# A change to a kernel

A Trainium2 kernel in raw Bass. Each change is traced through the code before it is run; then its result is given, and at the end why.

## The inputs

From the reference program:

~~~python
kernel_name = 'mk_vit_tower_d1_tok_img512_r4_4118a8'
~~~

The reference program's inputs, by name, type and shape:

~~~text
x: float32 [64, 3, 176, 208]
L0_tok_W: float32 [128, 768]
L0_tok_b: float32 [128]
L0_tok_cls_token: float32 [1, 1, 128]
L0_tok_pos_emb: float32 [1, 144, 1]
L0_attn_Wq: float32 [128, 128]
L0_attn_Wk: float32 [128, 128]
L0_attn_Wv: float32 [128, 128]
L0_attn_Wb: float32 [8, 128]
L0_attn_mixing: float32 [8, 128]
L0_attn_Wd: float32 [128, 128]
L0_attn_bd: float32 [128]
L0_ffn_gate_w: float32 [16, 128]
L0_ffn_expert_bias: float32 [16]
L0_ffn_shared_gate_up: float32 [256, 128]
L0_ffn_shared_down: float32 [128, 128]
L0_ffn_expert_gate_up: float32 [16, 256, 128]
L0_ffn_expert_down: float32 [16, 128, 128]
~~~

## The kernel

This version passes the check below. Parts that the changes do not touch are left out, as marked.

~~~python
from contextlib import ExitStack
import concourse.bass as bass
from concourse import mybir
F32 = mybir.dt.float32
F32R = mybir.dt.float32r
I32 = mybir.dt.int32
ALU = mybir.AluOpType
ACT = mybir.ActivationFunctionType
AX = mybir.AxisListType
D = 128
B = 64
NP = 143
L = NP + 1
T = B * L
PK = 6
IMG_LOAD = 2
H = 8
DH = D // H
PAIR = 2 * L
PAIRS = B // 2
HL = H * L
QT = HL // 128
SC = L // 2
TC = 512
TILES = T // TC
E = 16
NE = E + 1
TOPK = 3
EPS = 1e-5
LOWEST = -3.0e38
XN = 4
XC = 384
XT = XN * XC
XSTEPS = T // XT
def after(eng, sem, n):
    if not isinstance(n, int) or n > 0:
        eng.wait_ge(sem, n)
def norm_stage(nc, name, resid, xn, centre, mean_col, select, eye, eps, loads=()):
    N = 3
    Q = N * TC // 128
    STEPS = TILES // N
    with ExitStack() as ctx:
        def sb(what, shape, dt=F32):
            return ctx.enter_context(nc.sbuf_tensor(f"{name}_{what}", shape, dt))
        def sem(what):
            return ctx.enter_context(nc.semaphore(f"{name}_{what}"))
# ... lines 47 to 50 left out
        inv = sb("inv", [128, 128])
        inv_rows = sb("inv_rows", [128, 128])
        cen_ps = ctx.enter_context(nc.psum_tensor(f"{name}_cen_ps", [D, N, TC], F32))
        inv_ps = ctx.enter_context(nc.psum_tensor(f"{name}_inv_ps", [D, N, TC], F32))
        var_ps = ctx.enter_context(nc.psum_tensor(f"{name}_var_ps", [128, 512], F32))
        turn_ps = ctx.enter_context(nc.psum_tensor(f"{name}_turn_ps", [128, 512], F32))
        x_high, x_split, centred, squared = sem("x_high"), sem("x_split"), sem("centred"), sem("squared")
        var_ready, std_ready, inv_ready = sem("var_ready"), sem("std_ready"), sem("inv_ready")
        loaded = sem("loaded")
        turned, rows_ready, spread, normed = sem("turned"), sem("rows_ready"), sem("spread"), sem("normed")
        block = ctx.enter_context(nc.Block())
        def steps(eng, step):
            for i in range(2):
                step(i, i, False)
            with eng.Fori(1, STEPS // 2 - 1) as i:
                step(i * 2, 0, False)
                step(i * 2 + 1, 1, False)
            for i in range(STEPS - 2, STEPS):
                step(i, i % 2, i == STEPS - 1)
        @block.tensor
        def _(pe):
            def centring(i, k):
                pe.wait_ge(x_split, i * N + k + 1)
                after(pe, squared, (i - 1) * N + k + 1)
                pe.matmul(cen_ps[:, k, :], centre[:, :], x_hi[:, k, :], start=True, stop=False)
                pe.matmul(cen_ps[:, k, :], centre[:, :], x_lo[:, k, :], start=False, stop=True).then_inc(centred, 1)
            def step(i, par, last):
                after(pe, std_ready, i)
                for k in range(N):
                    pe.wait_ge(squared, i * N + k + 1)
                    for q in range(4 * k, 4 * k + 4):
                        mm = pe.matmul(var_ps[:, q:q + 1], sq[:, k, bass.ts(q % 4, 128)], mean_col[:, :],
                                       start=True, stop=True, skip_group_check=True)
                mm.then_inc(var_ready, 1)
                if not last:
                    centring(i + 1, 0)
                    centring(i + 1, 1)
                pe.wait_ge(inv_ready, i + 1)
                pe.transpose(turn_ps[:, 0:128], inv[:, :], eye[:, :]).then_inc(turned, 1)
                if not last:
                    centring(i + 1, 2)
                pe.wait_ge(rows_ready, i + 1)
                for k in range(N):
                    after(pe, normed, (i - 1) * N + k + 1)
                    for q in range(4 * k, 4 * k + 4):
                        mm = pe.matmul(inv_ps[:, k, bass.ts(q % 4, 128)], select[:, q, :], inv_rows[:, :],
                                       start=True, stop=True, skip_group_check=True)
                    mm.then_inc(spread, 1)
            for k in range(N):
                centring(0, k)
            steps(pe, step)
        @block.scalar
        def _(act):
            def step(i, par, last):
                for k in range(N):
                    act.wait_ge(centred, i * N + k + 1)
                    after(act, var_ready, i)
                    act.activation(sq[:, k, :], cen_ps[:, k, :], ACT.Square)
                    after(act, normed, (i - 2) * N + k + 1)
                    act.activation(cen[:, par, k, :], cen_ps[:, k, :], ACT.Copy).then_inc(squared, 1)
                act.wait_ge(var_ready, i + 1)
                after(act, inv_ready, i)
                act.activation(std[:, :], var_ps[:, 0:Q], ACT.Sqrt, bias=eps[:, 0:1]).then_inc(std_ready, 1)
            steps(act, step)
        @block.sync
        def _(sp):
            for dst, src in loads:
                sp.dma_start(dst, src).then_inc(loaded, 16)
            if loads:
                sp.wait_ge(loaded, 16 * len(loads))
        @block.gpsimd
        def _(pool):
            def low_parts(i):
                for k in range(N):
                    pool.wait_ge(x_high, i * N + k + 1)
                    pool.tensor_tensor(x_lo[:, k, :], resid[:, bass.ds(i * (N * TC) + k * TC, TC)],
                                       x_hi[:, k, :].bitcast(F32), ALU.subtract).then_inc(x_split, 1)
            low_parts(0)
            with pool.Fori(1, STEPS) as i:
                low_parts(i)
        @block.vector
        def _(dve):
            def high_parts(i):
                for k in range(N):
                    after(dve, centred, (i - 1) * N + k + 1)
                    dve.tensor_scalar(x_hi[:, k, :], resid[:, bass.ds(i * (N * TC) + k * TC, TC)], 1.0, None,
                                      ALU.mult).then_inc(x_high, 1)
            def step(i, par, last):
                dve.wait_ge(std_ready, i + 1)
                after(dve, turned, i)
                dve.reciprocal(inv[:, 0:Q], std[:, :]).then_inc(inv_ready, 1)
                dve.wait_ge(turned, i + 1)
                after(dve, spread, i * N)
                dve.tensor_copy(inv_rows[:, :], turn_ps[:, 0:128]).then_inc(rows_ready, 1)
                if not isinstance(i, int) or i < STEPS - 2:
                    high_parts(i + 2)
                for k in range(N):
                    dve.wait_ge(spread, i * N + k + 1)
                    dve.tensor_tensor(xn[:, bass.ds(i * (N * TC) + k * TC, TC)], cen[:, par, k, :],
                                      inv_ps[:, k, :], ALU.mult).then_inc(normed, 1)
            dve.memset(inv[:, Q:128], 0.0)
            high_parts(0)
            high_parts(1)
            steps(dve, step)
def tower(nc, xp, w_tok, cols, pos, wq, wk, wv_t, wd_t, gate_t, ebias, egu_t, ed_t, ident, centring, powers, out):
    LC = IMG_LOAD * NP
    outer = ExitStack()
    with outer:
        def sb(name, shape, dt=F32):
            return outer.enter_context(nc.sbuf_tensor(name, shape, dt))
        resid = sb("resid", [D, T])
        xn = sb("xn", [D, T])
        gu_hi = sb("gu_hi", [D, NE, 2 * D], F32R)
        gu_lo = sb("gu_lo", [D, NE, 2 * D], F32R)
        b_hi = sb("b_hi", [D, H, D], F32R)
        b_lo = sb("b_lo", [D, H, D], F32R)
        centre = sb("centre", [D, D], F32R)
        select = sb("select", [D, 12, D])
        mean_col = sb("mean_col", [D, 1])
        ones = sb("ones", [D, D])
        eps = sb("eps", [D, 1])
        eye = sb("eye", [D, D])
        wv_sb = sb("wv_sb", [D, D])
        wd_sb = sb("wd_sb", [D, D])
        gw_sb = sb("gw_sb", [D, E])
        eb_sb = sb("eb_sb", [128, E])
# ... lines 177 to 180 left out
        gates_dram = nc.dram_tensor("gates_dram", (XSTEPS, E, XT), F32, kind="Internal").ap()
        with ExitStack() as ctx:
            def sb2(name, shape, dt=F32):
                return ctx.enter_context(nc.sbuf_tensor(name, shape, dt))
            def sem(name):
                return ctx.enter_context(nc.semaphore(name))
# ... lines 187 to 193 left out
            emb_ps = ctx.enter_context(nc.psum_tensor("emb_ps", [D, 4, 512], F32))
            b_ps = ctx.enter_context(nc.psum_tensor("b_ps", [D, 2, 512], F32))
# ... lines 196 to 208 left out
            LOADS = B // IMG_LOAD
            @block.sync
            def _(sp):
                sp.dma_start(wt_sb[:, :, :], w_tok.rearrange("k p d -> p k d")).then_inc(wt_in, 16)
                sp.dma_start(col_sb[:, :], cols).then_inc(pos_in, 16)
                sp.dma_start(posb[:, :], pos.partition_broadcast(D)).then_inc(pos_in, 16)
                def load(i):
                    for s in range(4):
                        after(sp, mm_done, (i - 1) * 4 + s + 1)
                        sp.dma_start(patches[:, s, :, :],
                                     xp[bass.ds(i * 4 + s, 1)].rearrange("o p k n -> (o p) k n")).then_inc(load_in[s], 16)
                load(0)
                with sp.Fori(1, LOADS // 4) as i:
                    load(i)
            @block.scalar
            def _(act):
                act.dma_start(wq_sb[:, :], wq).then_inc(attn_in, 16)
                act.dma_start(wk_sb[:, :], wk).then_inc(attn_in, 16)
                act.dma_start(wv_sb[:, :], wv_t).then_inc(rest_in, 16)
                act.dma_start(wd_sb[:, :], wd_t).then_inc(rest_in, 16)
                act.dma_start(gw_sb[:, :], gate_t).then_inc(rest_in, 16)
                act.dma_start(eye[:, :], ident).then_inc(rest_in, 16)
                act.dma_start(centre_raw[:, :], centring).then_inc(rest_in, 16)
                act.dma_start(eb_sb[:, :], ebias.partition_broadcast(128)).then_inc(rest_in, 16)
                act.dma_start(pow_sb[:, :], powers).then_inc(rest_in, 16)
                for h in range(0, H, 4):
                    act.wait_ge(b_ready, h // 4 + 1)
                    act.activation(b_hi[:, h:h + 4, :], b_ps[:, h // 4, :].rearrange("p (a b) -> p a b", a=4),
                                   ACT.Copy).then_inc(b_high, 1)
                act.wait_ge(rest_in, 16 * 7)
                act.activation(centre[:, :], centre_raw[:, :], ACT.Copy)
                for q in range(12):
                    act.activation(select[:, q, :], eye[:, q:q + 1].broadcast_to([D, D]), ACT.Copy)
            @block.gpsimd
            def _(pool):
                pool.memset(mean_col[:, :], 1.0 / D)
                pool.memset(ones[:, :], 1.0)
                pool.memset(eps[:, :], EPS)
            @block.tensor
            def _(pe):
                for h in range(H):
                    pe.wait_ge(wkm_ready, h + 1)
                    mm = pe.matmul(b_ps[:, h // 4, bass.ts(h % 4, D)], wq_sb[:, :], wkm[:, h, :],
                                   start=True, stop=True, skip_group_check=True)
                    if h % 4 == 3:
                        mm.then_inc(b_ready, 1)
                pe.wait_ge(wt_in, 16)
                def step(i):
                    for s in range(4):
                        pe.wait_ge(load_in[s], i * 16 + 16)
                        after(pe, stored, (i - 1) * 4 + s + 1)
                        for k in range(PK):
                            mm = pe.matmul(emb_ps[:, s, 0:LC], wt_sb[:, k, :], patches[:, s, k, :],
                                           start=(k == 0), stop=(k == PK - 1))
                        mm.then_inc(mm_done, 1)
                step(0)
                with pe.Fori(1, LOADS // 4) as i:
                    step(i)
# ... lines 267 to 290 left out
        with ExitStack() as ctx:
            def sb3(name, shape, dt=F32):
                return ctx.enter_context(nc.sbuf_tensor(name, shape, dt))
            def sem(name):
                return ctx.enter_context(nc.semaphore(name))
# ... lines 296 to 306 left out
            ps = ctx.enter_context(nc.psum_tensor("attn_ps", [128, 8, 512], F32))
# ... lines 308 to 328 left out
            ORDER = [("s", 0, 0), ("s", 0, 1), ("s", 0, 2), ("y", 0), ("s", 1, 0), ("y", 1), ("y", 2), ("s", 1, 1),
# ... lines 330 to 332 left out
            Y_BY_VECTOR = [0, 1, 2, 3, 4, 6]
            ADD_AT = (0, 1)
            INVERT_AFTER = [("t", 0, 1), ("t", 0, 3)]
            T_BY_VECTOR = [(0, 0), (0, 1), (0, 3), (0, 5), (1, 1), (1, 3), (1, 5)]
# ... lines 337 to 356 left out
            def _(pool):
                def one_round(j, par):
                    if has(j, 0, PAIRS - 2):
                        low_part(j + 1)
                    if has(j, 0, PAIRS - 1):
                        for m in range(2):
                            pool.wait_ge(inv_ready, j * 2 + m + 1)
                            pool.tensor_tensor(probs[:, par, m, :, :], probs[:, par, m, :, :],
                                               inv_sum[:, par, m, :].unsqueeze(2).broadcast_to([128, QT, L]),
                                               ALU.mult).then_inc(probs_ready, 1)
                def low_part(j):
                    pool.wait_ge(x_high, j + 1)
                    pool.tensor_tensor(x_lo[:, :], x_st[:, :], x_hi[:, :].bitcast(F32),
                                       ALU.subtract).then_inc(split_done, 1)
                low_part(0)
                rounds(pool, one_round)
# ... lines 373 to 488 left out
            def _(dve):
                def copy_x(j):
                    src = xn[:, bass.ds(j * PAIR, PAIR)]
                    dve.tensor_scalar(x_st[:, :], src, 1.0, None, ALU.mult)
                    dve.tensor_scalar(x_hi[:, :], src, 1.0, None, ALU.mult).then_inc(x_high, 1)
                def store_v(j, par):
                    values = ps[0:SC, 6, :].rearrange("s (q j o c) -> s q j o c", q=4, j=4, o=2)
# ... lines 496 to 498 left out
                def add_output(j):
                    dve.wait_ge(o_ready, j + 1)
                    cols_ = resid[:, bass.ds(j * PAIR, PAIR)]
                    dve.scalar_tensor_tensor(cols_, ps[:, 7, 0:PAIR], col_sb[:, 2:3], cols_,
                                             ALU.add, ALU.add).then_inc(added, 1)
                def invert(j, par, m):
                    dve.wait_ge(exp_done, j * 2 + m + 1)
                    dve.reciprocal(inv_sum[:, par, m, :], row_sum[:, par, m, :]).then_inc(inv_ready, 1)
                def one_round(j, par):
                    if has(j, 0, PAIRS - 1):
# ... lines 509 to 514 left out
                    for what, *arg in ORDER:
                        if what == "s" and has(j, 0, PAIRS - 1):
# ... lines 517 to 520 left out
                            dve.tensor_reduce(neg_max[:, par, m, 3 * g:3 * g + 3],
                                              ps[:, 3 * m + g, 0:3 * L].rearrange("p (a l) -> p a l", a=3),
                                              AX.X, ALU.max, negate=True).then_inc(max_ready, 1)
                        store(dve, j, par, True, what, *arg)
                        if (what, *arg) in INVERT_AFTER and has(j, 0, PAIRS - 1):
# ... lines 526 to 534 left out
        down_hi = sb("down_hi", [D, NE, D], F32R)
        down_lo = sb("down_lo", [D, NE, D], F32R)
        raw = ExitStack()
        gu_raw = raw.enter_context(nc.sbuf_tensor("gu_raw", [D, NE, 2 * D], F32))
        down_raw = raw.enter_context(nc.sbuf_tensor("down_raw", [D, NE, D], F32))
        norm_stage(nc, "norm2", resid, xn, centre, mean_col, select, eye, eps,
                   [(gu_raw[:, :, :], egu_t), (down_raw[:, :, :], ed_t)])
        with ExitStack() as ctx:
            def sb4(name, shape, dt=F32):
                return ctx.enter_context(nc.sbuf_tensor(name, shape, dt))
            def sem(name):
                return ctx.enter_context(nc.semaphore(name))
            N = 3
            Q = N * TC // 128
            W = E + 8
            note = sb4("note", [D, 1])
            x_copy = sb4("x_copy", [D, N, TC])
# ... lines 552 to 557 left out
            counts = sb4("counts", [1, XSTEPS * Q * E])
            taken = sb4("taken", [1, XSTEPS, E])
# ... lines 560 to 567 left out
            tok_ps = ctx.enter_context(nc.psum_tensor("tok_ps", [128, 512], F32))
            gate_ps = ctx.enter_context(nc.psum_tensor("gate_ps", [E, N, TC], F32))
            count_ps = ctx.enter_context(nc.psum_tensor("count_ps", [128, 512], F32))
            count_ready = sem("count_ready")
            weights_high = sem("weights_high")
            x_copied = sem("x_copied")
            x_used = sem("x_used")
            aff_ready = sem("aff_ready")
            dve_step = sem("dve_step")
            gate_ready = sem("gate_ready")
            gate_turned = sem("gate_turned")
            gate_stored = sem("gate_stored")
            gate_out = sem("gate_out")
            counted = sem("counted")
            flagged = sem("flagged")
            block = ctx.enter_context(nc.Block())
            STEPS = TILES // N
            @block.tensor
            def _(pe):
                def logits(i):
                    after(pe, aff_ready, i)
                    for k in range(N):
                        pe.wait_ge(x_copied, i * N + k + 1)
                        for j in range(4):
                            mm = pe.matmul(tok_ps[:, bass.ts(4 * k + j, E)], x_copy[:, k, bass.ts(j, 128)], gw_sb[:, :],
                                           start=True, stop=True, skip_group_check=True)
                        mm.then_inc(x_used, 1)
                def turn_gates(i):
                    pe.wait_ge(gate_ready, i + 1)
                    pe.matmul(count_ps[0:1, 0:Q * E], ones[:, 0:1], chosen[:, :, :].rearrange("p q e -> p (q e)"),
                              start=True, stop=True).then_inc(count_ready, 1)
                    for k in range(N):
                        after(pe, gate_stored, (i - 1) * N + k + 1)
                        for j in range(4):
                            mm = pe.transpose(gate_ps[:, k, bass.ts(j, 128)], gate[:, 4 * k + j, :], eye[:, :])
                        mm.then_inc(gate_turned, 1)
                logits(0)
                logits(1)
                turn_gates(0)
                with pe.Fori(1, STEPS - 1) as i:
                    logits(i + 1)
                    turn_gates(i)
                turn_gates(STEPS - 1)
            @block.scalar
            def _(act):
                def affinities(i):
                    act.wait_ge(x_used, i * N + N)
                    after(act, gate_ready, i)
                    act.activation(aff[:, :, :], tok_ps[:, 0:Q * E].rearrange("p (q e) -> p q e", e=E),
                                   ACT.Sigmoid).then_inc(aff_ready, 1)
                def store_gates(i):
                    after(act, gate_out, i * 16)
                    for k in range(N):
                        act.wait_ge(gate_turned, i * N + k + 1)
                        act.activation(gate_t_sb[:, k, :], gate_ps[:, k, :], ACT.Identity).then_inc(gate_stored, 1)
                def copy_x(i):
                    after(act, x_used, i * N)
                    act.activation(note[:, :], eps[:, :], ACT.Copy)
                    for k in range(N):
                        act.activation(x_copy[:, k, :], xn[:, bass.ds(i * (N * TC) + k * TC, TC)],
                                       ACT.Copy).then_inc(x_copied, 1)
                copy_x(0)
                affinities(0)
                copy_x(1)
                affinities(1)
                copy_x(2)
                store_gates(0)
                with act.Fori(1, STEPS - 2) as i:
                    affinities(i + 1)
                    copy_x(i + 2)
                    store_gates(i)
                affinities(STEPS - 1)
                store_gates(STEPS - 2)
                store_gates(STEPS - 1)
            @block.gpsimd
            def _(pool):
                for e in range(NE):
                    pool.wait_ge(weights_high, e + 1)
                    pool.tensor_tensor(gu_lo[:, e, :], gu_raw[:, e, :], gu_hi[:, e, :].bitcast(F32), ALU.subtract)
                    pool.tensor_tensor(down_lo[:, e, :], down_raw[:, e, :], down_hi[:, e, :].bitcast(F32),
                                       ALU.subtract)
            @block.vector
            def _(dve):
                dve.memset(score[:, :, :], LOWEST)
                dve.memset(wanted[:, :, :], LOWEST).then_inc(dve_step, 1)
                for e in range(NE):
                    dve.tensor_scalar(gu_hi[:, e, :], gu_raw[:, e, :], 1.0, None, ALU.mult)
                    dve.tensor_scalar(down_hi[:, e, :], down_raw[:, e, :], 1.0, None,
                                      ALU.mult).then_inc(weights_high, 1)
                dve.wait_ge(dve_step, 1)
                CH = 8
                def keep_counts(i):
                    dve.wait_ge(count_ready, i + 1)
                    dve.tensor_scalar(counts[:, bass.ds(i * (Q * E), Q * E)],
                                      count_ps[0:1, 0:Q * E], 1.0, None, ALU.mult).then_inc(counted, 1)
                def step(i):
                    base = i * CH + 1
                    dve.wait_ge(aff_ready, i + 1)
                    dve.tensor_tensor(score[:, :, 0:E], aff[:, :, :],
                                      eb_sb[:, :].unsqueeze(1).broadcast_to([128, Q, E]), ALU.add).then_inc(dve_step, 1)
                    dve.wait_ge(dve_step, base + 1)
                    dve.memset(total_eps[:, :], 0.0)
                    for q in range(Q):
                        a = dve.max(top[:, q, :], score[:, q, 0:E])
                    a.then_inc(dve_step, 1)
                    dve.wait_ge(dve_step, base + 2)
                    dve.tensor_copy(wanted[:, :, 0:TOPK], top[:, :, 0:TOPK]).then_inc(dve_step, 1)
                    dve.wait_ge(dve_step, base + 3)
                    dve.memset(inv[:, :], 0.0)
                    for q in range(Q):
                        a = dve.match_replace(left[:, q, :], wanted[:, q, :], score[:, q, :], LOWEST)
                    a.then_inc(dve_step, 1)
                    if not isinstance(i, int) or i > 0:
                        keep_counts(i - 1)
                    dve.wait_ge(dve_step, base + 4)
                    dve.tensor_scalar(chosen[:, :, :], left[:, :, 0:E], LOWEST, None, ALU.is_le)
                    dve.scalar_tensor_tensor(picked[:, :, :], left[:, :, 0:E], LOWEST, aff[:, :, :],
                                             ALU.is_le, ALU.mult).then_inc(dve_step, 1)
                    dve.wait_ge(dve_step, base + 5)
                    dve.tensor_reduce(total[:, :], picked[:, :, :], AX.X, ALU.add).then_inc(dve_step, 1)
                    dve.wait_ge(dve_step, base + 6)
                    dve.tensor_scalar(total_eps[:, :], total[:, :], 1e-9, None, ALU.add).then_inc(dve_step, 1)
                    dve.wait_ge(dve_step, base + 7)
                    dve.reciprocal(inv[:, :], total_eps[:, :]).then_inc(dve_step, 1)
                    dve.wait_ge(dve_step, base + 8)
                    after(dve, gate_turned, i * N)
                    dve.tensor_tensor(gate[:, :, :], picked[:, :, :],
                                      inv[:, :].unsqueeze(2).broadcast_to([128, Q, E]), ALU.mult).then_inc(gate_ready, 1)
                step(0)
                with dve.Fori(1, STEPS) as i:
                    step(i)
                keep_counts(STEPS - 1)
                dve.wait_ge(counted, STEPS)
                dve.tensor_reduce(taken[:, :, :], counts[:, :].rearrange("o (s q e) -> o s e q", q=Q, e=E),
                                  AX.X, ALU.add).then_inc(flagged, 1)
                dve.wait_ge(flagged, 1)
                dve.scalar_tensor_tensor(bits[:, :, :], taken[:, :, :], 0.5,
                                         pow_sb[:, :].unsqueeze(1).broadcast_to([1, XSTEPS, E]),
                                         ALU.is_gt, ALU.mult).then_inc(flagged, 1)
                dve.wait_ge(flagged, 2)
                dve.tensor_reduce(bit_sum[:, :], bits[:, :, :], AX.X, ALU.add).then_inc(flagged, 1)
                dve.wait_ge(flagged, 3)
                dve.tensor_copy(active[:, :], bit_sum[:, :])
            @block.sync
            def _(sp):
                with sp.Fori(0, STEPS) as i:
                    sp.wait_ge(gate_stored, i * N + N)
                    sp.dma_start(gates_dram[bass.ds(i, 1)].rearrange("o e (k c) -> (o e) k c", k=N),
                                 gate_t_sb[:, :, :]).then_inc(gate_out, 16)
                sp.wait_ge(gate_out, STEPS * 16)
        raw.close()
        with ExitStack() as ctx:
            def sb5(name, shape, dt=F32):
                return ctx.enter_context(nc.sbuf_tensor(name, shape, dt))
            def sem(name):
                return ctx.enter_context(nc.semaphore(name))
# ... lines 724 to 734 left out
            g_ps = ctx.enter_context(nc.psum_tensor("g_ps", [D, 2, 512], F32))
            u_ps = ctx.enter_context(nc.psum_tensor("u_ps", [D, 2, 512], F32))
            acc_ps = ctx.enter_context(nc.psum_tensor("acc_ps", [D, XN, 512], F32))
# ... lines 738 to 753 left out
            block = ctx.enter_context(nc.Block())
            def over_steps(eng, eng_name, shared_unit, routed_unit, counters, closing=lambda i: None):
                used = eng.alloc_register(f"{eng_name}_used")
                def load_used(i):
# ... lines 758 to 790 left out
            def _(sp):
                routed = sp.alloc_register("sp_routed")
                buf = sp.alloc_register("sp_buf")
                sp.reg_mov(routed, 0)
                sp.reg_mov(buf, 0)
                def load_gates(i, e):
                    r, b = sp.snap(routed), sp.snap(buf)
                    sp.wait_ge(gates_free, r + 1)
                    for half in range(2):
                        part = bass.ts(half, XT // 2)
                        sp.wait_ge(gates_in[half], r * 16 + 16)
                        sp.dma_start(gates[:, bass.ds(b + half * (XT // 2), XT // 2)],
                                     gates_dram[bass.ds(i, 1), e - 1, part].partition_broadcast(D)
                                     ).then_inc(gates_in[half], 16)
                    sp.reg_sub(buf, XT, buf)
                over_steps(sp, "sp", lambda i: None, load_gates, [(routed, 0, 1)])
# ... lines 807 to 970 left out
def kernel(**inputs):
# ... lines 972 to 1000 left out
    for name, v in laid.items():
        arrays[name] = np.ascontiguousarray(v)
        args.append(nc.dram_tensor(name, arrays[name].shape, F32, kind="ExternalInput").ap())
    out = nc.dram_tensor("out", (D, T), F32, kind="ExternalOutput").ap()
# ... lines 1005 to 1008 left out
~~~

## The check

Each version is built for the chip and then run in the instruction-level simulator with its race detector on. The run must end, and the outputs must be finite and agree with the reference within bounds. A version can fail by a data race, a semaphore race, a deadlock, NaN or inf, wrong values, a read of memory that it has not written, or a refusal by the build. The simulator fills memory that was never written with NaN and refuses most reads of bytes that still belong to an earlier tile. The race detector takes semaphore waits and drains, with what follows from them, as order. Queue order serves between TensorE's matmuls and transposes, except in the row-tile case below; on another engine it does not order a compute instruction's write after an earlier compute instruction's read, whatever the distance. It also counts as data races, when nothing orders them, two engines on one PSUM bank and 32-partition quadrant, reads included; two matmuls from different row tiles of one tiling mode into one bank and quadrant; and two Pool instructions in which different Q7 cores both read or both write the same 16 partitions, the cores being counted from each operand's start partition. A wait on an engine's compute instruction covers its earlier compute instructions. Most reads of SBUF or PSUM bytes last written under another tensor's name are refused, padding included.

## Change 1, to the kernel above

~~~diff
--- before.py
+++ after.py
@@ -1,4 +1,5 @@
 from contextlib import ExitStack
+from types import SimpleNamespace
 import concourse.bass as bass
 from concourse import mybir
 F32 = mybir.dt.float32
@@ -35,7 +36,7 @@
 def after(eng, sem, n):
     if not isinstance(n, int) or n > 0:
         eng.wait_ge(sem, n)
-def norm_stage(nc, name, resid, xn, centre, mean_col, select, eye, eps, loads=()):
+def norm_stage(nc, name, resid, xn, centre, mean_col, select, eye, eps, beside=None):
     N = 3
     Q = N * TC // 128
     STEPS = TILES // N
@@ -53,11 +54,11 @@
         cen_ps = ctx.enter_context(nc.psum_tensor(f"{name}_cen_ps", [D, N, TC], F32))
         inv_ps = ctx.enter_context(nc.psum_tensor(f"{name}_inv_ps", [D, N, TC], F32))
         var_ps = ctx.enter_context(nc.psum_tensor(f"{name}_var_ps", [128, 512], F32))
-        turn_ps = ctx.enter_context(nc.psum_tensor(f"{name}_turn_ps", [128, 512], F32))
         x_high, x_split, centred, squared = sem("x_high"), sem("x_split"), sem("centred"), sem("squared")
         var_ready, std_ready, inv_ready = sem("var_ready"), sem("std_ready"), sem("inv_ready")
-        loaded = sem("loaded")
         turned, rows_ready, spread, normed = sem("turned"), sem("rows_ready"), sem("spread"), sem("normed")
+        if beside:
+            beside = beside(ctx, var_ps, normed)
         block = ctx.enter_context(nc.Block())
         def steps(eng, step):
             for i in range(2):
@@ -86,7 +87,9 @@
                     centring(i + 1, 0)
                     centring(i + 1, 1)
                 pe.wait_ge(inv_ready, i + 1)
-                pe.transpose(turn_ps[:, 0:128], inv[:, :], eye[:, :]).then_inc(turned, 1)
+                pe.transpose(var_ps[:, 128:256], inv[:, :], eye[:, :]).then_inc(turned, 1)
+                if beside:
+                    beside.pe(pe, i)
                 if not last:
                     centring(i + 1, 2)
                 pe.wait_ge(rows_ready, i + 1)
@@ -96,9 +99,16 @@
                         mm = pe.matmul(inv_ps[:, k, bass.ts(q % 4, 128)], select[:, q, :], inv_rows[:, :],
                                        start=True, stop=True, skip_group_check=True)
                     mm.then_inc(spread, 1)
+                    if beside:
+                        beside.pe_late(pe, i, k)
             for k in range(N):
                 centring(0, k)
             steps(pe, step)
+            if beside:
+                for i in (STEPS, STEPS + 1):
+                    beside.pe(pe, i)
+                    for k in range(N):
+                        beside.pe_late(pe, i, k)
         @block.scalar
         def _(act):
             def step(i, par, last):
@@ -111,13 +121,18 @@
                 act.wait_ge(var_ready, i + 1)
                 after(act, inv_ready, i)
                 act.activation(std[:, :], var_ps[:, 0:Q], ACT.Sqrt, bias=eps[:, 0:1]).then_inc(std_ready, 1)
+                if beside:
+                    beside.act(act, i)
+            if beside:
+                beside.act_start(act)
             steps(act, step)
-        @block.sync
-        def _(sp):
-            for dst, src in loads:
-                sp.dma_start(dst, src).then_inc(loaded, 16)
-            if loads:
-                sp.wait_ge(loaded, 16 * len(loads))
+            if beside:
+                for i in (STEPS, STEPS + 1):
+                    beside.act(act, i)
+        if beside:
+            @block.sync
+            def _(sp):
+                beside.sync(sp)
         @block.gpsimd
         def _(pool):
             def low_parts(i):
@@ -126,8 +141,12 @@
                     pool.tensor_tensor(x_lo[:, k, :], resid[:, bass.ds(i * (N * TC) + k * TC, TC)],
                                        x_hi[:, k, :].bitcast(F32), ALU.subtract).then_inc(x_split, 1)
             low_parts(0)
+            if beside:
+                beside.pool(pool, 0)
             with pool.Fori(1, STEPS) as i:
                 low_parts(i)
+                if beside:
+                    beside.pool(pool, i)
         @block.vector
         def _(dve):
             def high_parts(i):
@@ -136,22 +155,36 @@
                     dve.tensor_scalar(x_hi[:, k, :], resid[:, bass.ds(i * (N * TC) + k * TC, TC)], 1.0, None,
                                       ALU.mult).then_inc(x_high, 1)
             def step(i, par, last):
+                if beside:
+                    beside.dve_first(dve, i)
                 dve.wait_ge(std_ready, i + 1)
                 after(dve, turned, i)
                 dve.reciprocal(inv[:, 0:Q], std[:, :]).then_inc(inv_ready, 1)
                 dve.wait_ge(turned, i + 1)
                 after(dve, spread, i * N)
-                dve.tensor_copy(inv_rows[:, :], turn_ps[:, 0:128]).then_inc(rows_ready, 1)
+                dve.tensor_copy(inv_rows[:, :], var_ps[:, 128:256]).then_inc(rows_ready, 1)
                 if not isinstance(i, int) or i < STEPS - 2:
                     high_parts(i + 2)
+                if beside:
+                    beside.dve_second(dve, i)
                 for k in range(N):
                     dve.wait_ge(spread, i * N + k + 1)
                     dve.tensor_tensor(xn[:, bass.ds(i * (N * TC) + k * TC, TC)], cen[:, par, k, :],
                                       inv_ps[:, k, :], ALU.mult).then_inc(normed, 1)
+                if beside:
+                    beside.dve_last(dve, i)
             dve.memset(inv[:, Q:128], 0.0)
             high_parts(0)
             high_parts(1)
+            if beside:
+                beside.dve_start(dve)
             steps(dve, step)
+            if beside:
+                for i in (STEPS, STEPS + 1):
+                    beside.dve_first(dve, i)
+                    beside.dve_second(dve, i)
+                    beside.dve_last(dve, i)
+                beside.dve_end(dve)
 def tower(nc, xp, w_tok, cols, pos, wq, wk, wv_t, wd_t, gate_t, ebias, egu_t, ed_t, ident, centring, powers, out):
     LC = IMG_LOAD * NP
     outer = ExitStack()
@@ -162,8 +195,6 @@
         xn = sb("xn", [D, T])
         gu_hi = sb("gu_hi", [D, NE, 2 * D], F32R)
         gu_lo = sb("gu_lo", [D, NE, 2 * D], F32R)
-        b_hi = sb("b_hi", [D, H, D], F32R)
-        b_lo = sb("b_lo", [D, H, D], F32R)
         centre = sb("centre", [D, D], F32R)
         select = sb("select", [D, 12, D])
         mean_col = sb("mean_col", [D, 1])
@@ -178,6 +209,9 @@
         wb4 = sb("wb4", [D, H])
         pow_sb = sb("pow_sb", [1, E])
         active = sb("active", [1, XSTEPS], I32)
+        until_attention = ExitStack()
+        b_hi = until_attention.enter_context(nc.sbuf_tensor("b_hi", [D, H, D], F32R))
+        b_lo = until_attention.enter_context(nc.sbuf_tensor("b_lo", [D, H, D], F32R))
         gates_dram = nc.dram_tensor("gates_dram", (XSTEPS, E, XT), F32, kind="Internal").ap()
         with ExitStack() as ctx:
             def sb2(name, shape, dt=F32):
@@ -532,14 +566,13 @@
                     store_y(dve, 0, h)
                 rounds(dve, one_round)
                 add_output(PAIRS - 1)
+        until_attention.close()
         down_hi = sb("down_hi", [D, NE, D], F32R)
         down_lo = sb("down_lo", [D, NE, D], F32R)
         raw = ExitStack()
         gu_raw = raw.enter_context(nc.sbuf_tensor("gu_raw", [D, NE, 2 * D], F32))
         down_raw = raw.enter_context(nc.sbuf_tensor("down_raw", [D, NE, D], F32))
-        norm_stage(nc, "norm2", resid, xn, centre, mean_col, select, eye, eps,
-                   [(gu_raw[:, :, :], egu_t), (down_raw[:, :, :], ed_t)])
-        with ExitStack() as ctx:
+        def route(ctx, misc_ps, normed):
             def sb4(name, shape, dt=F32):
                 return ctx.enter_context(nc.sbuf_tensor(name, shape, dt))
             def sem(name):
@@ -547,16 +580,17 @@
             N = 3
             Q = N * TC // 128
             W = E + 8
+            STEPS = TILES // N
+            CH = 8
+            x_copy = sb4("x_copy", [D, N, TC])
             note = sb4("note", [D, 1])
-            x_copy = sb4("x_copy", [D, N, TC])
             aff = sb4("aff", [128, Q, E])
             score = sb4("score", [128, Q, W])
             top = sb4("top", [128, Q, 8])
             wanted = sb4("wanted", [128, Q, 8])
             left = sb4("left", [128, Q, W])
             chosen = sb4("chosen", [128, Q, E])
-            counts = sb4("counts", [1, XSTEPS * Q * E])
-            taken = sb4("taken", [1, XSTEPS, E])
+            counts = sb4("counts", [1, XSTEPS * E])
             bits = sb4("bits", [1, XSTEPS, E])
             bit_sum = sb4("bit_sum", [1, XSTEPS])
             picked = sb4("picked", [128, Q, E])
@@ -565,156 +599,147 @@
             inv = sb4("inv", [128, Q])
             gate = sb4("gate", [128, Q, E])
             gate_t_sb = sb4("gate_t_sb", [E, N, TC])
-            tok_ps = ctx.enter_context(nc.psum_tensor("tok_ps", [128, 512], F32))
-            gate_ps = ctx.enter_context(nc.psum_tensor("gate_ps", [E, N, TC], F32))
-            count_ps = ctx.enter_context(nc.psum_tensor("count_ps", [128, 512], F32))
-            count_ready = sem("count_ready")
-            weights_high = sem("weights_high")
+            gate_ps = ctx.enter_context(nc.psum_tensor("gate_ps", [E, TC], F32))
+            tok_ps = misc_ps[:, 256:256 + Q * E]
+            count_ps = misc_ps[0:1, 256 + Q * E:256 + Q * E + E]
+            raw_in = sem("raw_in")
+            weight_high = sem("weight_high")
             x_copied = sem("x_copied")
             x_used = sem("x_used")
             aff_ready = sem("aff_ready")
             dve_step = sem("dve_step")
             gate_ready = sem("gate_ready")
+            count_ready = sem("count_ready")
+            counted = sem("counted")
+            flagged = sem("flagged")
             gate_turned = sem("gate_turned")
             gate_stored = sem("gate_stored")
             gate_out = sem("gate_out")
-            counted = sem("counted")
-            flagged = sem("flagged")
-            block = ctx.enter_context(nc.Block())
-            STEPS = TILES // N
-            @block.tensor
-            def _(pe):
-                def logits(i):
-                    after(pe, aff_ready, i)
-                    for k in range(N):
-                        pe.wait_ge(x_copied, i * N + k + 1)
-                        for j in range(4):
-                            mm = pe.matmul(tok_ps[:, bass.ts(4 * k + j, E)], x_copy[:, k, bass.ts(j, 128)], gw_sb[:, :],
-                                           start=True, stop=True, skip_group_check=True)
-                        mm.then_inc(x_used, 1)
-                def turn_gates(i):
-                    pe.wait_ge(gate_ready, i + 1)
-                    pe.matmul(count_ps[0:1, 0:Q * E], ones[:, 0:1], chosen[:, :, :].rearrange("p q e -> p (q e)"),
-                              start=True, stop=True).then_inc(count_ready, 1)
-                    for k in range(N):
-                        after(pe, gate_stored, (i - 1) * N + k + 1)
-                        for j in range(4):
-                            mm = pe.transpose(gate_ps[:, k, bass.ts(j, 128)], gate[:, 4 * k + j, :], eye[:, :])
-                        mm.then_inc(gate_turned, 1)
-                logits(0)
-                logits(1)
-                turn_gates(0)
-                with pe.Fori(1, STEPS - 1) as i:
-                    logits(i + 1)
-                    turn_gates(i)
-                turn_gates(STEPS - 1)
-            @block.scalar
-            def _(act):
-                def affinities(i):
-                    act.wait_ge(x_used, i * N + N)
-                    after(act, gate_ready, i)
-                    act.activation(aff[:, :, :], tok_ps[:, 0:Q * E].rearrange("p (q e) -> p q e", e=E),
-                                   ACT.Sigmoid).then_inc(aff_ready, 1)
-                def store_gates(i):
-                    after(act, gate_out, i * 16)
-                    for k in range(N):
-                        act.wait_ge(gate_turned, i * N + k + 1)
-                        act.activation(gate_t_sb[:, k, :], gate_ps[:, k, :], ACT.Identity).then_inc(gate_stored, 1)
-                def copy_x(i):
-                    after(act, x_used, i * N)
+            def within(i, lo):
+                return not isinstance(i, int) or 0 <= i - lo < STEPS
+            def pe_logits(pe, i):
+                if not within(i, 1):
+                    return
+                after(pe, aff_ready, i - 1)
+                for k in range(N):
+                    pe.wait_ge(x_copied, (i - 1) * N + k + 1)
+                    for j in range(4):
+                        mm = pe.matmul(tok_ps[:, bass.ts(4 * k + j, E)], x_copy[:, k, bass.ts(j, 128)], gw_sb[:, :],
+                                       start=True, stop=True, skip_group_check=True)
+                    mm.then_inc(x_used, 1)
+            def pe_turn_gates(pe, i, k):
+                if not within(i, 2):
+                    return
+                if k == 0:
+                    pe.wait_ge(gate_ready, i - 1)
+                    for q in range(Q):
+                        mm = pe.matmul(count_ps, ones[:, 0:1], chosen[:, q, :], start=(q == 0), stop=(q == Q - 1),
+                                       skip_group_check=True)
+                    mm.then_inc(count_ready, 1)
+                pe.wait_ge(gate_stored, (i - 2) * N + k + 1)
+                for j in range(4):
+                    mm = pe.transpose(gate_ps[:, bass.ts(j, 128)], gate[:, 4 * k + j, :], eye[:, :])
+                mm.then_inc(gate_turned, 1)
+            def act_start(act):
+                act.activation(note[:, :], eps[:, :], ACT.Copy).then_inc(gate_stored, 1)
+            def act_step(act, i):
+                if within(i, 1):
+                    act.wait_ge(normed, i * N)
+                    after(act, x_used, (i - 1) * N)
                     act.activation(note[:, :], eps[:, :], ACT.Copy)
                     for k in range(N):
-                        act.activation(x_copy[:, k, :], xn[:, bass.ds(i * (N * TC) + k * TC, TC)],
+                        act.activation(x_copy[:, k, :], xn[:, bass.ds((i - 1) * (N * TC) + k * TC, TC)],
                                        ACT.Copy).then_inc(x_copied, 1)
-                copy_x(0)
-                affinities(0)
-                copy_x(1)
-                affinities(1)
-                copy_x(2)
-                store_gates(0)
-                with act.Fori(1, STEPS - 2) as i:
-                    affinities(i + 1)
-                    copy_x(i + 2)
-                    store_gates(i)
-                affinities(STEPS - 1)
-                store_gates(STEPS - 2)
-                store_gates(STEPS - 1)
-            @block.gpsimd
-            def _(pool):
-                for e in range(NE):
-                    pool.wait_ge(weights_high, e + 1)
-                    pool.tensor_tensor(gu_lo[:, e, :], gu_raw[:, e, :], gu_hi[:, e, :].bitcast(F32), ALU.subtract)
-                    pool.tensor_tensor(down_lo[:, e, :], down_raw[:, e, :], down_hi[:, e, :].bitcast(F32),
-                                       ALU.subtract)
-            @block.vector
-            def _(dve):
+                    act.wait_ge(x_used, i * N)
+                    after(act, gate_ready, i - 1)
+                    act.activation(aff[:, :, :], tok_ps.rearrange("p (q e) -> p q e", e=E),
+                                   ACT.Sigmoid).then_inc(aff_ready, 1)
+                if within(i, 2):
+                    act.wait_ge(gate_out, (i - 1) * 16)
+                    for k in range(N):
+                        act.wait_ge(gate_turned, (i - 2) * N + k + 1)
+                        act.activation(gate_t_sb[:, k, :], gate_ps[:, :], ACT.Identity).then_inc(gate_stored, 1)
+            def pool_step(pool, i):
+                if isinstance(i, int):
+                    pool.memset(note[:, :], 0.0)
+                    pool.memset(total_eps[:, :], 0.0).then_inc(gate_out, 16)
+                    pool.wait_ge(raw_in, 32)
+                for m in range(2 if isinstance(i, int) else 3):
+                    e = m if isinstance(i, int) else i * 3 - 1 + m
+                    for width, src, hi, lo in ((2 * D, gu_raw, gu_hi, gu_lo), (D, down_raw, down_hi, down_lo)):
+                        cols_ = bass.ds(e * width, width)
+                        src, hi, lo = (t[:, :, :].rearrange("d e c -> d (e c)")[:, cols_] for t in (src, hi, lo))
+                        pool.tensor_tensor(hi, src, ones[:, 0:1].broadcast_to([D, width]),
+                                           ALU.mult).then_inc(weight_high, 1)
+                        pool.wait_ge(weight_high, e * 2 + (1 if width == 2 * D else 2))
+                        pool.tensor_tensor(lo, src, hi.bitcast(F32), ALU.subtract)
+            def dve_start(dve):
                 dve.memset(score[:, :, :], LOWEST)
                 dve.memset(wanted[:, :, :], LOWEST).then_inc(dve_step, 1)
-                for e in range(NE):
-                    dve.tensor_scalar(gu_hi[:, e, :], gu_raw[:, e, :], 1.0, None, ALU.mult)
-                    dve.tensor_scalar(down_hi[:, e, :], down_raw[:, e, :], 1.0, None,
-                                      ALU.mult).then_inc(weights_high, 1)
                 dve.wait_ge(dve_step, 1)
-                CH = 8
-                def keep_counts(i):
-                    dve.wait_ge(count_ready, i + 1)
-                    dve.tensor_scalar(counts[:, bass.ds(i * (Q * E), Q * E)],
-                                      count_ps[0:1, 0:Q * E], 1.0, None, ALU.mult).then_inc(counted, 1)
-                def step(i):
-                    base = i * CH + 1
-                    dve.wait_ge(aff_ready, i + 1)
-                    dve.tensor_tensor(score[:, :, 0:E], aff[:, :, :],
-                                      eb_sb[:, :].unsqueeze(1).broadcast_to([128, Q, E]), ALU.add).then_inc(dve_step, 1)
-                    dve.wait_ge(dve_step, base + 1)
-                    dve.memset(total_eps[:, :], 0.0)
-                    for q in range(Q):
-                        a = dve.max(top[:, q, :], score[:, q, 0:E])
-                    a.then_inc(dve_step, 1)
-                    dve.wait_ge(dve_step, base + 2)
-                    dve.tensor_copy(wanted[:, :, 0:TOPK], top[:, :, 0:TOPK]).then_inc(dve_step, 1)
-                    dve.wait_ge(dve_step, base + 3)
-                    dve.memset(inv[:, :], 0.0)
-                    for q in range(Q):
-                        a = dve.match_replace(left[:, q, :], wanted[:, q, :], score[:, q, :], LOWEST)
-                    a.then_inc(dve_step, 1)
-                    if not isinstance(i, int) or i > 0:
-                        keep_counts(i - 1)
-                    dve.wait_ge(dve_step, base + 4)
-                    dve.tensor_scalar(chosen[:, :, :], left[:, :, 0:E], LOWEST, None, ALU.is_le)
-                    dve.scalar_tensor_tensor(picked[:, :, :], left[:, :, 0:E], LOWEST, aff[:, :, :],
-                                             ALU.is_le, ALU.mult).then_inc(dve_step, 1)
-                    dve.wait_ge(dve_step, base + 5)
-                    dve.tensor_reduce(total[:, :], picked[:, :, :], AX.X, ALU.add).then_inc(dve_step, 1)
-                    dve.wait_ge(dve_step, base + 6)
-                    dve.tensor_scalar(total_eps[:, :], total[:, :], 1e-9, None, ALU.add).then_inc(dve_step, 1)
-                    dve.wait_ge(dve_step, base + 7)
-                    dve.reciprocal(inv[:, :], total_eps[:, :]).then_inc(dve_step, 1)
-                    dve.wait_ge(dve_step, base + 8)
-                    after(dve, gate_turned, i * N)
-                    dve.tensor_tensor(gate[:, :, :], picked[:, :, :],
-                                      inv[:, :].unsqueeze(2).broadcast_to([128, Q, E]), ALU.mult).then_inc(gate_ready, 1)
-                step(0)
-                with dve.Fori(1, STEPS) as i:
-                    step(i)
-                keep_counts(STEPS - 1)
+            def dve_top(dve, i):
+                if not within(i, 2):
+                    return
+                base = (i - 2) * CH + 1
+                dve.wait_ge(aff_ready, i - 1)
+                dve.tensor_tensor(score[:, :, 0:E], aff[:, :, :],
+                                  eb_sb[:, :].unsqueeze(1).broadcast_to([128, Q, E]), ALU.add).then_inc(dve_step, 1)
+                dve.wait_ge(dve_step, base + 1)
+                dve.memset(total_eps[:, :], 0.0)
+                for q in range(Q):
+                    a = dve.max(top[:, q, :], score[:, q, 0:E])
+                a.then_inc(dve_step, 1)
+                dve.wait_ge(dve_step, base + 2)
+                dve.tensor_copy(wanted[:, :, 0:TOPK], top[:, :, 0:TOPK]).then_inc(dve_step, 1)
+            def dve_gates(dve, i):
+                if not within(i, 2):
+                    return
+                base = (i - 2) * CH + 1
+                dve.wait_ge(dve_step, base + 3)
+                dve.memset(inv[:, :], 0.0)
+                for q in range(Q):
+                    a = dve.match_replace(left[:, q, :], wanted[:, q, :], score[:, q, :], LOWEST)
+                a.then_inc(dve_step, 1)
+                dve.wait_ge(dve_step, base + 4)
+                dve.tensor_scalar(chosen[:, :, :], left[:, :, 0:E], LOWEST, None, ALU.is_le)
+                dve.scalar_tensor_tensor(picked[:, :, :], left[:, :, 0:E], LOWEST, aff[:, :, :],
+                                         ALU.is_le, ALU.mult).then_inc(dve_step, 1)
+                dve.wait_ge(dve_step, base + 5)
+                dve.tensor_reduce(total[:, :], picked[:, :, :], AX.X, ALU.add).then_inc(dve_step, 1)
+                dve.wait_ge(dve_step, base + 6)
+                dve.tensor_scalar(total_eps[:, :], total[:, :], 1e-9, None, ALU.add).then_inc(dve_step, 1)
+                dve.wait_ge(dve_step, base + 7)
+                dve.reciprocal(inv[:, :], total_eps[:, :]).then_inc(dve_step, 1)
+                dve.wait_ge(dve_step, base + 8)
+                dve.wait_ge(gate_stored, (i - 2) * N + 1)
+                dve.tensor_tensor(gate[:, :, :], picked[:, :, :],
+                                  inv[:, :].unsqueeze(2).broadcast_to([128, Q, E]), ALU.mult).then_inc(gate_ready, 1)
+            def dve_counts(dve, i):
+                if within(i, 2):
+                    dve.wait_ge(count_ready, i - 1)
+                    dve.tensor_scalar(counts[:, bass.ds((i - 2) * E, E)], count_ps, 1.0, None,
+                                      ALU.mult).then_inc(counted, 1)
+            def dve_flags(dve):
                 dve.wait_ge(counted, STEPS)
-                dve.tensor_reduce(taken[:, :, :], counts[:, :].rearrange("o (s q e) -> o s e q", q=Q, e=E),
-                                  AX.X, ALU.add).then_inc(flagged, 1)
-                dve.wait_ge(flagged, 1)
-                dve.scalar_tensor_tensor(bits[:, :, :], taken[:, :, :], 0.5,
+                dve.scalar_tensor_tensor(bits[:, :, :], counts[:, :].rearrange("o (s e) -> o s e", e=E), 0.5,
                                          pow_sb[:, :].unsqueeze(1).broadcast_to([1, XSTEPS, E]),
                                          ALU.is_gt, ALU.mult).then_inc(flagged, 1)
+                dve.wait_ge(flagged, 1)
+                dve.tensor_reduce(bit_sum[:, :], bits[:, :, :], AX.X, ALU.add).then_inc(flagged, 1)
                 dve.wait_ge(flagged, 2)
-                dve.tensor_reduce(bit_sum[:, :], bits[:, :, :], AX.X, ALU.add).then_inc(flagged, 1)
-                dve.wait_ge(flagged, 3)
                 dve.tensor_copy(active[:, :], bit_sum[:, :])
-            @block.sync
-            def _(sp):
+            def sync(sp):
+                sp.dma_start(gu_raw[:, :, :], egu_t).then_inc(raw_in, 16)
+                sp.dma_start(down_raw[:, :, :], ed_t).then_inc(raw_in, 16)
                 with sp.Fori(0, STEPS) as i:
-                    sp.wait_ge(gate_stored, i * N + N)
+                    sp.wait_ge(gate_stored, i * N + N + 1)
                     sp.dma_start(gates_dram[bass.ds(i, 1)].rearrange("o e (k c) -> (o e) k c", k=N),
                                  gate_t_sb[:, :, :]).then_inc(gate_out, 16)
-                sp.wait_ge(gate_out, STEPS * 16)
+                sp.wait_ge(gate_out, STEPS * 16 + 16)
+            return SimpleNamespace(pe=pe_logits, pe_late=pe_turn_gates, act_start=act_start, act=act_step,
+                                   pool=pool_step, dve_start=dve_start, dve_first=dve_top, dve_second=dve_gates,
+                                   dve_last=dve_counts, dve_end=dve_flags, sync=sync)
+        norm_stage(nc, "norm2", resid, xn, centre, mean_col, select, eye, eps, route)
         raw.close()
         with ExitStack() as ctx:
             def sb5(name, shape, dt=F32):
~~~

### Trace

1. The diff, hunk by hunk.
 - `SimpleNamespace` is imported, and `norm_stage` takes `beside` in place of `loads`.
 - `turn_ps` and `loaded` go. `beside(ctx, var_ps, normed)` makes the routing buffers inside the norm stage.
 - PE: the transpose writes `var_ps[:, 128:256]`, `beside.pe` follows it, `beside.pe_late` follows each spread, and there are two tail trips.
 - ACT: `act_start` comes before the steps, `beside.act` after each Sqrt, then two tail trips.
 - SP, Pool and DVE get hooks, and DVE copies from `var_ps[:, 128:256]`.
 - `b_hi` and `b_lo` move to `until_attention`, closed before `down_hi`.
 - The routing block becomes `route`: `tok_ps` is `var_ps` columns 256:448, `count_ps` is row 0 columns 448:464, `gate_ps` has one bank, `counts` has 96 values, `taken` goes, and `gate_stored` and `gate_out` are primed.

2. PSUM banks. `cen_ps` 3, `inv_ps` 3, `var_ps` 1 and `gate_ps` 1 make 8. `gate_ps` [16, 512] fp32 is exactly 2 KiB. This fits, and one bank, called V here, now holds var, transpose, logits and counts.

3. SBUF in bytes per partition, since the total comes near the limit.
 - Outer: `resid` and `xn` 73728; `gu_hi` and `gu_lo` 34816; `centre` 512; `select` 6144; `ones`, `eye`, `wv_sb`, `wd_sb` 2048; `gw_sb`, `eb_sb` 128; the rest about 200. That is about 117580.
 - `down_hi` and `down_lo` 17408, raw tensors 26112: about 161100.
 - Norm: `inv` and `inv_rows` 1024. The declarations in lines 47 to 50 are left out; from their use, `x_hi`, `x_lo`, `sq` and a doubled `cen` would take 30720 and `std` 48. About 192890.
 - Route: 6144 + 4 + 768 + 1152 + 384 + 384 + 1152 + 768 + 384 + 384 + 24 + 768 + 144 + 768 + 6144 = 19372. About 212260.
 The Trainium skill (SBUF) gives about 208 KiB usable, 212992. Several hundred bytes remain, so no refusal follows from the printed lines, though the margin is thin.

4. Weight split on Pool. At i = 0, e = 0, 1. At i = 1..5, e = 3i-1..3i+1, so 2..16. All 17 are covered. `weight_high` reaches 2e+1 and 2e+2, matching the waits. `raw_in` 32 needs both DMAs in full. Pool touches only SBUF here, so the operands are legal.

5. Primed semaphores. Could `gate_out >= 16` be met by the first DMA instead of Pool's increment? That DMA waits for `gate_stored >= 4`, and ACT raises it past 1 only after its own wait on `gate_out` 16. Only Pool can meet it. ACT at i = 3 waits for 32, so DMA 0 is complete. SP ends at 6*16+16 = 112. For `gate_stored`, PE at i = 2, k = 0 waits for 1, at k = 1 for 2. The counts agree.

6. Are the priming instructions themselves ordered? ACT's first instruction is `act.activation(note[:, :], eps[:, :], ACT.Copy).then_inc(gate_stored, 1)`. Pool, after `low_parts(0)`, runs `pool.memset(note[:, :], 0.0)`. Both write `note`.
 Pool's waits before it are `x_high` 1, 2, 3, raised by DVE's `high_parts(0)`, which waits for nothing of ACT because `after(dve, centred, -2..0)` drops out. ACT has no wait before `act_start`. Neither instruction precedes the other by any semaphore. The block start does not order the two. This is a write-write race on SBUF, present on every schedule as a missing order.

7. `total_eps`, the companion: Pool memsets it at i = 0 and DVE at i = 2. DVE's `normed` 4..6 needs `spread`, then `centred`, then `x_split` 4..6, which Pool raises in `low_parts(1)` after that memset. This one is ordered.

8. Bank V without the hook. PE writes var, ACT Sqrt waits for `var_ready`, the transpose waits for `inv_ready` i+1, which follows `std_ready` i+1. DVE copies after `turned`, and PE passes `rows_ready` i+1 before the next var matmul. Sharing var and transpose is therefore sound when `beside` is None.

9. Bank V with the hook, trip i = 1.
 - PE: `pe.transpose(var_ps[:, 128:256], ...)` raises `turned` to 2, then `beside.pe` waits for `x_copied` 1, 2, 3 and writes `tok_ps`. `pe.wait_ge(rows_ready, 2)` comes only later.
 - DVE: waits for `turned` 2 and `spread` 3, then reads `var_ps[:, 128:256]` and raises `rows_ready` to 2.
 - ACT: after Sqrt of step 1 it waits for `normed` 3, which belongs to DVE step 0, and raises `x_copied`.
 Does `x_copied` imply DVE's copy of step 1? No: `normed` 3 precedes it. PE's logits write bank V with nothing ordering them against DVE's read. The columns differ, but the Trainium skill (PSUM) says that different engines on one bank and 32-partition quadrant collide regardless of address. This is a bank conflict.

10. Middle trip, i = 3. The same pair stands: `x_copied` 7..9 follows `normed` 9 from DVE step 2. ACT's Sigmoid reads V after `x_used` 9, and DVE's copy of step 3 is unordered with it as well. PE's count matmuls wait for `gate_ready` 2, which does not imply the Sigmoid of step 3. DVE's count read after `count_ready` 2 is not awaited by PE's next var matmuls, which wait for `std_ready` and `squared`. More pairs on V are thus open.

11. Last trips, i = 6, 7. There is no transpose into `var_ps`. At i = 6, logits read `xn` step 5 after `normed` 18; at i = 7, only gates of step 5 are turned. `within` bounds them correctly. `gate` is reused at i after `gate_stored` (i-2)*3+1, which implies that every previous transpose was done. The reuse of `gate` closes.

12. Deadlock. At i = 2, PE logits need `aff_ready` 1 from ACT step 1, and that Sigmoid needs `x_used` 3 from PE step 1. In `pe_late`, `gate_ready` 1 comes from DVE's `dve_second` of step 2, which precedes its `spread` waits and needs `aff_ready` 1 and `gate_stored` 1. ACT's store at i = 2 needs `gate_turned` 1..3, while PE interleaves these with spreads that need `normed`, supplied by DVE. No cycle appears.

13. Weighing. The build should go through and the run would probably finish. The `note` pair is met almost at the start, and the `var_ps` pair of PE logits against DVE's copy at step 1 is independent of it. Both lack an order whatever the timing. The forecast is a data race.

Verdict before the run: it fails with a data race (chance of passing: 3 in 100).

### Result

The version failed with a data race.

~~~text
RaceCondition: Single-core race (core 0)
WRITE(note) without proper synchronization with prior op WRITE(note) which is Activation instruction #931, but this WRITE is only synchronized with Activation instructions through #930.
Prior Instruction I-3291 : ACT Activation out=[dt.float32@note_set:[[1, 128], [1, 1]]] in=[dt.float32@eps_set:[[1, 128], [1, 1]], 0, 1, 0] func=ActivationFunctionType.Copy  update:S[gate_stored]++1
Current Instruction I-3521 :  PL Memset out=[dt.float32@note_set:[[1, 128], [1, 1]]] mode=Const constant=0 
~~~

## Trying a fix

Step 6 found it: #931 is the `act_start` Copy into `note`, #930 the last ACT instruction Pool's `note` memset is ordered after. Only `total_eps` needs that priming, so the `note` memset goes. Steps 9 and 10 name open pairs on `var_ps`; three PE waits close them.

~~~diff
--- before.py
+++ after.py
@@ -90,4 +90,5 @@
                 pe.transpose(var_ps[:, 128:256], inv[:, :], eye[:, :]).then_inc(turned, 1)
                 if beside:
+                    pe.wait_ge(rows_ready, i + 1)
                     beside.pe(pe, i)
                 if not last:
@@ -633,4 +634,5 @@
                 if k == 0:
                     pe.wait_ge(gate_ready, i - 1)
+                    pe.wait_ge(aff_ready, min(i, STEPS) if isinstance(i, int) else i)
                     for q in range(Q):
                         mm = pe.matmul(count_ps, ones[:, 0:1], chosen[:, q, :], start=(q == 0), stop=(q == Q - 1),
@@ -641,4 +643,6 @@
                     mm = pe.transpose(gate_ps[:, bass.ts(j, 128)], gate[:, 4 * k + j, :], eye[:, :])
                 mm.then_inc(gate_turned, 1)
+                if k == N - 1:
+                    pe.wait_ge(counted, i - 1)
             def act_start(act):
                 act.activation(note[:, :], eps[:, :], ACT.Copy).then_inc(gate_stored, 1)
@@ -662,5 +666,4 @@
             def pool_step(pool, i):
                 if isinstance(i, int):
-                    pool.memset(note[:, :], 0.0)
                     pool.memset(total_eps[:, :], 0.0).then_inc(gate_out, 16)
                     pool.wait_ge(raw_in, 32)
~~~

`note` is then ACT's alone. On `var_ps`, DVE's copy precedes the logits, the Sigmoid precedes the counts, and the counts' read precedes the next var matmuls. The new risk is a deadlock: each awaited increment needs only PE work issued before its wait, and `aff_ready` is capped at 6 in the last tail trip. The left-out declarations and the margin in SBUF remain risks, though the first run got past the build. Chance of passing: 84 in 100.

The patched version passed the check.

The pass shows that the patched version ends with right values; it was not run on a chip. Dropping the memset cures the `note` race. No run tested the three PE waits alone. They give up overlap: `centring(i + 1, 2)` now also waits for DVE's copy, and the next var matmuls for the counts' copy. "Only `total_eps` needs that priming" is wrong: `gate_out` needs it, and the `total_eps` memset carries the increment.

## Why change 1 failed

The deciding rule is the check's: writes of the same bytes by two engines need an order that follows from semaphore waits or drains. In the earlier passing kernel only ACT wrote `note`, in `copy_x`, so the cross-engine pair did not exist.

No printed line reads `note`. Either final value is harmless, so for this pair only the checker objects.

Separately, the failing version lets PE's logits write the `var_ps` bank while DVE copies from it. The Trainium skill's PSUM page makes an overlap on one bank and quadrant a hardware error. No run shows that pair reported.

The trace in hindsight. The forecast was right, and step 6 decided it. Step 11 is false where it says "logits read `xn` step 5": the logits matmuls read `x_copy`, and it is ACT's copy that reads `xn` after `normed` 18. Step 10 is false where it calls ACT's Sigmoid and DVE's copy of step 3 unordered: that Sigmoid waits for `gate_ready` 2, which DVE raises in `dve_second` of trip 3, after the copy. Only at trip 1, where the `gate_ready` wait drops out, is this pair open.

The first result shows that the build accepts the version, so step 3's space doubt closes; that sum used left-out declarations. The patched version ran to its end with every wait of the failing version and three more, which bears out step 12's absence of deadlock.

The other pairs that steps 9 and 10 name do lack an order in the code. The patched version orders them before any run could report one, so the runs neither confirm nor refute them.

To carry over. When a change primes semaphores by dummy writes on several engines, check that each engine has its own scratch buffer, or that the writes are ordered, even if nobody reads the buffer. When it packs more results into a used PSUM bank, check the order between engines by bank and quadrant.
